# Two rounds of graph message passing over edges sorted by node

A Trainium2 kernel in raw Bass, and a series of changes to it. Each change is traced through the code, then its result is given.

The vector engine counts and ranks the edges by 128-node block, with prefix sums from the tensor engine, and Pool scatters the edge records into DRAM in that order. Each layer then runs 440 windows of 256 records through four slots: the sync engine loads records, Pool gathers node rows, the scalar and vector engines build messages and one-hot selectors, and the tensor engine sums them into PSUM banks. The vector engine adds each window's sum to the accumulator of its node block. Between the layers and at the end, loops over 49 node blocks apply the dense weights. Semaphores counted per window, slot or block order all of this by hand.

## The inputs

The reference program's inputs, by name, type and shape:

~~~text
x: float32 [6250, 160]
src: int32 [100000]
dst: int32 [100000]
edge_attr_16: float32 [100000, 16]
edge_attr_4: float32 [100000, 4]
node_vec1: float32 [6250, 1]
L0_gnn_wm000: float32 [64, 1, 64]
L0_gnn_wm011: float32 [64, 1, 32]
L0_gnn_wm101: float32 [32, 1, 32]
L0_gnn_wm110: float32 [32, 1, 64]
L0_gnn_lm0: float32 [64, 64]
L0_gnn_lm1: float32 [32, 32]
L0_gnn_wu000: float32 [64, 64, 64]
L0_gnn_wu011: float32 [64, 32, 32]
L0_gnn_wu101: float32 [32, 64, 32]
L0_gnn_wu110: float32 [32, 32, 64]
L0_gnn_lu0: float32 [64, 64]
L0_gnn_lu1: float32 [32, 32]
L1_gnn_W_ss: float32 [64, 64]
L1_gnn_W_sv: float32 [64, 32]
L1_gnn_W_vs: float32 [32, 32]
L1_gnn_W_vv: float32 [32, 64]
L1_gnn_W_rad: float32 [160, 16]
L1_gnn_b_rad: float32 [160]
L1_gnn_L_s: float32 [64, 64]
L1_gnn_L_v: float32 [32, 32]
~~~

## The kernel

This version passes the check below. Parts that the changes do not touch are left out, as marked.

~~~python
from contextlib import ExitStack
import concourse.bass as bass
from concourse import mybir
import numpy as np
P = 128
N, E = 6250, 100000
F, S, V = 160, 64, 32
NB = -(-N // P)
NBE = NB + NB % 2
NN = NB * P
EC = -(-E // P)
EN = EC * P
SW = 2 * P
SLOTS = 4
W = (EN + NB * (SW - 1)) // SW
W = -(-W // SLOTS) * SLOTS
Q = -(-W // P)
R0, R1 = 8, 32
CH = 17
PIECES = EC // CH
assert PIECES * CH == EC and PIECES % 2 == 0
A0 = F + F + 3 * S + 3 * V
HALF = A0 // 2
TW = 384
KC = -(-A0 // P)
WB, WT, WU, WF, WG, W110 = 0, KC * F, KC * F + 2 * TW, KC * F + 2 * TW + 2 * F, KC * F + 2 * TW + 4 * F, KC * F + 2 * TW + 5 * F
WS = W110 + 8 * S
C_ID, C_TRI, C_ONE, C_IOTA, C_WIN = 0, P, 2 * P, 3 * P, 4 * P
CW = 4 * P + Q
EPS = 1e-5
def program(nc, xin, rec0, rec1, key0, key1, wsmall, wscale, wbig, const, out):
    f32, i32 = mybir.dt.float32, mybir.dt.int32
    ALU, ACT, AX = mybir.AluOpType, mybir.ActivationFunctionType, mybir.AxisListType
    ds = bass.ds
    ctx = ExitStack()
    with ctx:
        ctx.enter_context(nc.allow_non_contiguous_dma(reason="short tables"))
        def sb(name, shape, dt=f32):
            return ctx.enter_context(nc.sbuf_tensor(name, shape, dt))
        def sem(name):
            return ctx.enter_context(nc.semaphore(name))
        hD = nc.dram_tensor("h_rows", [NN, F], f32).ap()
        tD = nc.dram_tensor("t_rows", [NN, TW], f32).ap()
        x2D = nc.dram_tensor("x2_rows", [NN, F], f32).ap()
        posD = [nc.dram_tensor(f"pos{l}", [P, EC], i32).ap() for l in range(2)]
        eD = [nc.dram_tensor(f"sorted{l}", [EN + SW, r], i32).ap() for l, r in ((0, R0), (1, R1))]
        tabD = [nc.dram_tensor(f"windows{l}", [2, Q * P], i32).ap() for l in range(2)]
        baseD = [nc.dram_tensor(f"bases{l}", [1, Q * P], f32).ap() for l in range(2)]
# ... lines 49 to 51 left out
        RW = 9392
# ... lines 53 to 62 left out
        ps = ctx.enter_context(nc.psum_tensor("ps", [P, 8, 512], f32))
        ident, tri, ones, iota = (cst[:, c:c + P] for c in (C_ID, C_TRI, C_ONE, C_IOTA))
        at = [0]
        def early(words):
            at[0] += words
            return acc[:, at[0] - words:at[0]]
# ... lines 69 to 73 left out
        tail = early(2 * R1).bitcast(i32)
        cnt, off, tot, incl, exc, nwin, nwi, wend, pad, mask, junk = (early(NBE) for _ in range(11))
        stats = early(NB * 6).rearrange("p (b s) -> p b s", s=6)
        mean, var, tmpn, rstd = (early(NB) for _ in range(4))
        wb_, wst, wpad, wbase = (early(Q) for _ in range(4))
        wsti, wbi = (early(Q).bitcast(i32) for _ in range(2))
        assert at[0] <= NB * A0
        in_key = [sem(f"in_key{l}") for l in range(2)]
        in_x, in_c, in_ws = sem("in_x"), sem("in_c"), sem("in_ws")
        cnt_ready, off_ready = sem("cnt_ready"), sem("off_ready")
        pos_ready, pos_stored = sem("pos_ready"), sem("pos_stored")
        tabs_ready, tabs_stored = sem("tabs_ready"), sem("tabs_stored")
        tail_ready, tail_stored = sem("tail_ready"), sem("tail_stored")
        var_ready, std_ready = sem("var_ready"), sem("std_ready")
        h_ready, h_stored = sem("h_ready"), sem("h_stored")
        acc_clear = sem("acc_clear")
        dv = sem("dv")
        dv_cnt = [sem(f"dv_cnt{l}") for l in range(2)]
        dv_rank = [sem(f"dv_rank{l}") for l in range(2)]
        dv_bn = sem("dv_bn")
        piece = [[sem(f"piece{l}{h}") for h in range(2)] for l in range(2)]
        sent = [[sem(f"sent{l}{h}") for h in range(2)] for l in range(2)]
        tab_in = sem("tab_in")
        pool_go = sem("pool_go")
        rec_in = [[sem(f"rec_in{l}{s}") for s in range(SLOTS)] for l in range(2)]
        row_in = [[sem(f"row_in{l}{s}") for s in range(SLOTS)] for l in range(2)]
        key_done = [sem(f"key_done{l}") for l in range(2)]
        scaled = [sem(f"scaled{l}") for l in range(2)]
        built = [sem(f"built{l}") for l in range(2)]
        summed = [sem(f"summed{l}") for l in range(2)]
        added = [sem(f"added{l}") for l in range(2)]
        attr_t, attr_c, gate_mm, gate_done = sem("attr_t"), sem("attr_c"), sem("gate_mm"), sem("gate_done")
        msg = sem("msg")
        wbig_in, u_x_in = sem("wbig_in"), sem("u_x_in")
        agg_c, agg_t, agg_t_sb, agg_mm, agg_sb = sem("agg_c"), sem("agg_t"), sem("agg_t_sb"), sem("agg_mm"), sem("agg_sb")
        h_t, h_t_sb, z1_mm, z1_used = sem("h_t"), sem("h_t_sb"), sem("z1_mm"), sem("z1_used")
        z0_mm, z0_prod, z0_sum = sem("z0_mm"), sem("z0_prod"), sem("z0_sum")
        g_done, g_t, g_t_sb, out_mm = sem("g_done"), sem("g_t"), sem("g_t_sb"), sem("out_mm")
        y_done, u_var, u_std, h2_done = sem("y_done"), sem("u_var"), sem("u_std"), sem("h2_done")
        h2_kept, h2_t, h2_t_sb, t_mm, t_sb = sem("h2_kept"), sem("h2_t"), sem("h2_t_sb"), sem("t_mm"), sem("t_sb")
        u_dve = sem("u_dve")
        u_t_out, u_x2_out = sem("u_t_out"), sem("u_x2_out")
        f_x_in, f_pe, f_act, f_dve, f_out = sem("f_x_in"), sem("f_pe"), sem("f_act"), sem("f_dve"), sem("f_out")
        xu = room[:, 0:SLOTS * 2 * A0].rearrange("p (s c f) -> p s c f", s=SLOTS, c=2)
        oh = room[:, SLOTS * 2 * A0:SLOTS * 2 * (A0 + P)].rearrange("p (s c f) -> p s c f", s=SLOTS, c=2)
        at[0] = 0
        def part(words):
            at[0] += words
            assert at[0] <= RW
            return room[:, at[0] - words:at[0]]
# ... lines 124 to 144 left out
        def loop(eng, n0, n1):
            return eng.Fori(n0, n1)
        block = ctx.enter_context(nc.Block())
        def send(sp, l):
            r, rec = ((R0, rec0), (R1, rec1))[l]
            sp.wait_ge(pos_stored, 16 * (l + 1))
            def one(j, h, first):
                k = j * 2 + h
                if not first:
                    sp.wait_ge(pos_stored, 16 * (l + 1))
                    sp.wait_ge(sent[l][h], j * (16 * CH))
                sp.dma_start(spos[:, h, :], posD[l][:, ds(k * CH, CH)]).then_inc(piece[l][h], 16)
                sp.dma_start(srec[:, h, 0:CH * r], rec[:, ds(k * (CH * r), CH * r)]).then_inc(piece[l][h], 16)
            for h in range(2):
                one(0, h, True)
            with loop(sp, 1, PIECES // 2) as j:
                for h in range(2):
                    one(j, h, False)
        def load_tables(sp, l):
            sp.wait_ge(tabs_stored, 48 * (l + 1))
            if l == 1:
                sp.wait_ge(added[0], W)
            sp.dma_start(tab[0:1, 0:W], tabD[l][0:1, 0:W]).then_inc(tab_in, 16)
            sp.dma_start(tab[0:1, W:2 * W], tabD[l][1:2, 0:W]).then_inc(tab_in, 16)
            sp.dma_start(base[:, :], baseD[l][0:1, 0:W].to_broadcast((P, W))).then_inc(tab_in, 16)
            sp.wait_ge(tab_in, 48 * (l + 1))
            sp.wait_ge(tail_stored, 32)
            for h in range(2):
                sp.wait_ge(sent[l][h], 16 * CH * (PIECES // 2))
        def windows(sp, l):
            r = (R0, R1)[l]
            def one(it, s, first):
                w = it * SLOTS + s
                start = sp.value_load(tab[0:1, ds(w, 1)], min_val=0, max_val=EN)
                if not first:
                    sp.wait_ge((summed[0], msg)[l], w - SLOTS + 1)
                dst = rw0[:, s, :, :].rearrange("p c r -> p (c r)") if l == 0 else rw1[:, s, :]
                sp.dma_start(dst, eD[l][ds(start, SW), :].rearrange("(p c) r -> p (c r)", c=2)).then_inc(rec_in[l][s], 16)
            for s in range(SLOTS):
                one(0, s, True)
            with loop(sp, 1, W // SLOTS) as it:
                for s in range(SLOTS):
                    one(it, s, False)
        def nodes_io(sp):
            def one(b, first):
                if not first:
                    sp.wait_ge(y_done, b)
                sp.dma_start(xb, xin[ds(b * P, P), :]).then_inc(u_x_in, 16)
                sp.wait_ge(y_done, b + 1)
                sp.dma_start(x2D[ds(b * P, P), :], y).then_inc(u_x2_out, 16)
                sp.wait_ge(t_sb, b + 1)
                sp.dma_start(tD[ds(b * P, P), :], tS).then_inc(u_t_out, 16)
            one(0, True)
            with loop(sp, 1, NB) as b:
                one(b, False)
        @block.sync
        def _(sp):
            sp.dma_start(keys.bitcast(i32), key0).then_inc(in_key[0], 16)
            sp.dma_start(cst[:, :], const).then_inc(in_c, 16)
            sp.dma_start(xs, xin.rearrange("(b p) f -> p b f", p=P)).then_inc(in_x, 16)
            sp.dma_start(ws[:, :], wsmall).then_inc(in_ws, 16)
            sp.dma_start(scl, wscale).then_inc(in_ws, 16)
            sp.wait_ge(tail_ready, 3)
# ... lines 208 to 210 left out
            for l in range(2):
                sp.wait_ge(pos_ready, l + 1)
                sp.dma_start(posD[l], posi.bitcast(i32)).then_inc(pos_stored, 16)
                sp.wait_ge(tabs_ready, l + 1)
                sp.dma_start(tabD[l][0, :].rearrange("(q p) -> p q", p=P), wsti).then_inc(tabs_stored, 16)
                sp.dma_start(tabD[l][1, :].rearrange("(q p) -> p q", p=P), wbi).then_inc(tabs_stored, 16)
                sp.dma_start(baseD[l][0, :].rearrange("(q p) -> p q", p=P), wbase).then_inc(tabs_stored, 16)
                if l == 0:
                    sp.dma_start(keys.bitcast(i32), key1).then_inc(in_key[1], 16)
                    sp.wait_ge(h_ready, 1)
                    sp.dma_start(hD.rearrange("(b p) f -> p b f", p=P), hS[:, :, :]).then_inc(h_stored, 16)
                    send(sp, 0)
            load_tables(sp, 0)
            windows(sp, 0)
            sp.wait_ge(summed[0], W)
            sp.dma_start(room[:, 0:S * S + V * V], wbig).then_inc(wbig_in, 16)
            nodes_io(sp)
            sp.wait_ge(u_t_out, 16 * NB)
            load_tables(sp, 1)
            windows(sp, 1)
            sp.wait_ge(u_x2_out, 16 * NB)
            def block_in(b, first):
                if not first:
                    sp.wait_ge(f_dve, b * 4)
                sp.dma_start(fx, x2D[ds(b * P, P), :]).then_inc(f_x_in, 16)
                sp.wait_ge(f_dve, (b + 1) * 4)
                sp.dma_start(out[ds(b * P, P), :], fo).then_inc(f_out, 16)
            sp.wait_ge(added[1], W)
            block_in(0, True)
            with loop(sp, 1, NB) as b:
                block_in(b, False)
            sp.wait_ge(f_out, 16 * NB)
        @block.gpsimd
        def _(pool):
            def scatter(l, load):
                r = (R0, R1)[l]
                def one(j, h):
                    pool.wait_ge(piece[l][h], (j + 1) * 32)
                    pool.sem_inc(pool_go, 1)
                    for k in range(CH):
                        nc.gpsimd.indirect_dma_start(
                            out=eD[l], out_offset=bass.IndirectOffsetOnAxis(ap=spos[:, h, k:k + 1], axis=0),
                            in_=srec[:, h, k * r:(k + 1) * r], in_offset=None).then_inc(sent[l][h], 16)
                if load:
                    def fetch(j, h, first):
                        k = j * 2 + h
                        if not first:
                            pool.wait_ge(sent[l][h], j * (16 * CH))
                        pool.dma_start(spos[:, h, :], posD[l][:, ds(k * CH, CH)]).then_inc(piece[l][h], 16)
                        pool.dma_start(srec[:, h, 0:CH * r], rec1[:, ds(k * (CH * r), CH * r)]).then_inc(piece[l][h], 16)
                    pool.wait_ge(pos_stored, 32)
                    for h in range(2):
                        pool.wait_ge(sent[0][h], 16 * CH * (PIECES // 2))
                    fetch(0, 0, True)
                    fetch(0, 1, True)
                    one(0, 0)
                    with loop(pool, 1, PIECES // 2) as j:
                        fetch(j, 0, False)
                        one(j - 1, 1)
                        fetch(j, 1, False)
                        one(j, 0)
                    one(PIECES // 2 - 1, 1)
                    for h in range(2):
                        pool.wait_ge(sent[l][h], 16 * CH * (PIECES // 2))
                else:
                    with loop(pool, 0, PIECES // 2) as j:
                        for h in range(2):
                            one(j, h)
            def gather(l):
                table = (hD, tD)[l]
                def one(it, s, first):
                    w = it * SLOTS + s
                    pool.wait_ge(rec_in[l][s], (it + 1) * 16)
                    if not first:
                        pool.wait_ge((summed[0], msg)[l], w - SLOTS + 1)
                    pool.sem_inc(pool_go, 1)
                    for c in range(2):
                        if l == 0:
                            dst, idx = xu[:, s, c, 0:F], rw0[:, s, c, 0:1]
                        else:
                            dst, idx = tb[:, s, c, :], rw1[:, s, c * R1:c * R1 + 1]
                        nc.gpsimd.indirect_dma_start(
                            out=dst, out_offset=None, in_=table,
                            in_offset=bass.IndirectOffsetOnAxis(ap=idx, axis=0)).then_inc(row_in[l][s], 16)
                for s in range(SLOTS):
                    one(0, s, True)
                with loop(pool, 1, W // SLOTS) as it:
                    for s in range(SLOTS):
                        one(it, s, False)
            scatter(0, False)
            pool.wait_ge(h_stored, 16)
            gather(0)
            scatter(1, True)
            pool.wait_ge(u_t_out, 16 * NB)
            pool.wait_ge(u_x2_out, 16 * NB)
            gather(1)
        @block.vector
        def _(dve):
            v = nc.vector
            class Steps:
                def __init__(self, s, start=0):
                    self.s, self.n, self.start = s, 0, start
                def inc(self, ins):
                    self.n += 1
                    ins.then_inc(self.s, 1)
                def link(self, ins):
                    self.inc(ins)
                    dve.wait_ge(self.s, self.start + self.n)
            c = Steps(dv)
            c.inc(v.memset(tail, 0))
            dve.wait_ge(dv, 1)
            for k in (1, R0 + 1, R1 + 1):
                v.memset(tail[:, k:k + 1], 2 * NN).then_inc(tail_ready, 1)
            def ranks(l):
                dve.wait_ge(in_key[l], 16)
                if l:
                    dve.wait_ge(pos_stored, 16)
                    dve.wait_ge(tabs_stored, 48)
                c.link(v.tensor_scalar(blki.bitcast(i32), keys.bitcast(i32), 7, None, ALU.arith_shift_right))
                c.link(v.tensor_copy(blkf, blki.bitcast(i32)))
                v.memset(junk[:, 2:3], 0.0).then_inc(dv_cnt[l], 1)
                with loop(dve, 0, NBE) as b:
                    dve.wait_ge(dv_cnt[l], b + 1)
                    v.tensor_scalar(eq[0], blkf, iota[:, ds(b, 1)], 0.0, ALU.is_equal, ALU.add,
                                    accum_out=cnt[:, ds(b, 1)]).then_inc(dv_cnt[l], 1)
                dve.wait_ge(dv_cnt[l], NBE + 1)
                c.inc(v.memset(junk[:, 0:1], 0.0))
                dve.wait_ge(dv, c.n)
                v.memset(junk[:, 0:1], 0.0).then_inc(cnt_ready, 1)
                dve.wait_ge(off_ready, l + 1)
                c.link(v.tensor_copy(tot, ps[:, 0, 64:64 + NBE]))
                c.link(v.tensor_tensor_scan(incl, ones[:, 0:NBE], tot, 0.0, ALU.mult, ALU.add))
                c.link(v.tensor_tensor(exc, incl, tot, ALU.subtract))
                c.link(v.tensor_tensor(off, exc, ps[:, 0, 0:NBE], ALU.add))
                c.link(v.tensor_scalar(off, off, -1.0, None, ALU.add))
                v.tensor_scalar(eq[0], blkf, iota[:, 0:1], None, ALU.is_equal).then_inc(dv_rank[l], 1)
                with loop(dve, 0, NBE // 2) as j:
                    for h in range(2):
                        b = j * 2 + h
                        n = j * 6 + h * 3 + 1
                        dve.wait_ge(dv_rank[l], n)
                        v.tensor_tensor_scan(run[h], ones[:, 0:1].to_broadcast((P, EC)), eq[h], off[:, ds(b, 1)],
                                             ALU.mult, ALU.add).then_inc(dv_rank[l], 1)
                        dve.wait_ge(dv_rank[l], n + 1)
                        v.tensor_scalar(eq[1 - h], blkf, iota[:, ds(b + 1, 1)], None, ALU.is_equal).then_inc(dv_rank[l], 1)
                        v.copy_predicated(rank, eq[h].bitcast(i32), run[h]).then_inc(dv_rank[l], 1)
                dve.wait_ge(dv_rank[l], 3 * NBE + 1)
                v.tensor_copy(posi.bitcast(i32), rank).then_inc(pos_ready, 1)
                c.link(v.tensor_scalar(nwin, tot, float(SW - 1), None, ALU.add))
                c.link(v.tensor_copy(nwi.bitcast(i32), nwin))
                c.link(v.tensor_scalar(nwi.bitcast(i32), nwi.bitcast(i32), SW.bit_length() - 1, None, ALU.arith_shift_right))
                c.link(v.tensor_copy(nwin, nwi.bitcast(i32)))
                c.link(v.tensor_tensor_scan(wend, ones[:, 0:NBE], nwin, 0.0, ALU.mult, ALU.add))
                c.link(v.scalar_tensor_tensor(pad, nwin, float(SW), tot, ALU.mult, ALU.subtract))
                for q in range(Q):
# ... lines 366 to 375 left out
                c.link(v.tensor_copy(wbi, wb_))
                v.memset(junk[:, 1:2], 0.0).then_inc(tabs_ready, 1)
            dve.wait_ge(in_c, 16)
            ranks(0)
# ... lines 380 to 396 left out
            def over(a):
                return a.rearrange("p (b o) -> p b o", o=1).to_broadcast((P, NB, F))
# ... lines 399 to 401 left out
            ranks(1)
            dve.wait_ge(pos_stored, 32)
            dve.wait_ge(tabs_stored, 96)
            dve.wait_ge(tail_stored, 32)
            dve.wait_ge(h_ready, 1)
            c.link(v.memset(acc[:, :], 0.0))
            dve.wait_ge(tab_in, 48)
            def products(it, s):
                dve.wait_ge(row_in[0][s], (it + 1) * 32)
                w = it * SLOTS + s
                dve.wait_ge(key_done[0], w + 1)
                for cc in range(2):
                    v.tensor_scalar(oh[:, s, cc, :], iota, base[:, ds(w, 1)], keyf[:, s, cc:cc + 1],
                                    ALU.add, ALU.is_equal).then_inc(built[0], 1)
                rr = rw0[:, s, :, 2:5].bitcast(f32)
                x0r = xu[:, s, :, 2 * F:2 * F + 3 * S].rearrange("p c (k u) -> p c k u", k=3)
                v.tensor_tensor(x0r, xu[:, s, :, 0:S].rearrange("p c (o u) -> p c o u", o=1).to_broadcast((P, 2, 3, S)),
                                rr.rearrange("p c (k o) -> p c k o", o=1).to_broadcast((P, 2, 3, S)), ALU.mult).then_inc(built[0], 1)
                x1r = xu[:, s, :, 2 * F + 3 * S:A0].rearrange("p c (u k) -> p c u k", k=3)
                v.tensor_tensor(x1r, xu[:, s, :, S:F].rearrange("p c (u k) -> p c u k", k=3),
                                rr.rearrange("p c (o k) -> p c o k", o=1).to_broadcast((P, 2, V, 3)), ALU.mult).then_inc(built[0], 1)
            def add(l, w, s, first):
                blk = dve.value_load(tab[0:1, ds(w + W, 1)], min_val=0, max_val=NB - 1)
                dve.wait_ge(summed[l], w + 1)
                if not first:
                    dve.wait_ge(added[l], w)
                if l == 0:
                    a = acc[:, ds(blk * A0, A0)].rearrange("p (j f) -> p j f", j=2)
                    t = ps[:, 2 * (s % 2):2 * (s % 2) + 2, 0:HALF]
                else:
                    a, t = acc1[:, ds(blk * F, F)], ps[:, s % 2, 0:F]
                v.tensor_tensor(a, a, t, ALU.add).then_inc(added[l], 1)
# ... lines 434 to 443 left out
            U_DVE = 28
            def node(b, first):
# ... lines 446 to 450 left out
                if not first:
                    dve.wait_ge(u_t_out, b * 16)
                gv, g2v = (t.rearrange("p (u w) -> p u w", u=V) for t in (g, g2))
                for k in range(3):
# ... lines 455 to 504 left out
            with loop(dve, 1, NB) as b:
                node(b, False)
            dve.wait_ge(tab_in, 96)
            dve.wait_ge(h2_kept, NB)
            c.link(v.memset(acc1, 0.0))
            def messages(it, s, first):
# ... lines 511 to 513 left out
                if not first:
                    dve.wait_ge(summed[1], w - 1)
                for cc in range(2):
                    v.tensor_scalar(oh1[:, t2, cc, :], iota, base[:, ds(w, 1)], keyf[:, s, cc:cc + 1],
                                    ALU.add, ALU.is_equal).then_inc(built[1], 1)
                dve.wait_ge(row_in[1][s], (it + 1) * 32)
                dve.wait_ge(scaled[1], (w + 1) * 2)
                n0 = w * 10
                ev = [[rw1[:, s, cc * R1 + 3 + d:cc * R1 + 4 + d].bitcast(f32) for d in range(3)] for cc in range(2)]
                for k, (d, o, n, t) in enumerate(((0, 0, S + V, F + S), (1, V, S + V, F), (2, V, S, F + 160), (2, S + 2 * V, V, F + S))):
                    for cc in range(2):
                        if k in (1, 2):
                            dve.wait_ge(built[1], n0 + 2 + 2 * (k - 1) + cc + 1)
                        m = mg[:, t2, cc, o:o + n]
                        v.scalar_tensor_tensor(m, tb[:, s, cc, t:t + n], ev[cc][d], m, ALU.mult, ALU.add).then_inc(built[1], 1)
                dve.wait_ge(gate_done, w + 1)
                dve.wait_ge(built[1], n0 + 10)
                m = mg[:, t2, :, :].rearrange("p c f -> p (c f)")
                v.tensor_tensor(m, m, gt[:, t2, :], ALU.mult).then_inc(msg, 1)
            for s in range(SLOTS):
                messages(0, s, s < 2)
# ... lines 535 to 541 left out
            dve.wait_ge(added[1], W)
            def last(b, first):
                n = Steps(f_dve, b * 4)
                if not first:
# ... lines 546 to 562 left out
        def _(act):
# ... lines 564 to 566 left out
            def dist(it, s, first):
                w = it * SLOTS + s
                act.wait_ge(rec_in[0][s], (it + 1) * 16)
                if not first:
                    act.wait_ge(built[0], (w - SLOTS + 1) * 4)
                a.activation(keyf[:, s, :], rw0[:, s, :, 1:2].rearrange("p c o -> p (c o)"), ACT.Copy).then_inc(key_done[0], 1)
                act.wait_ge(row_in[0][s], (it + 1) * 32)
                for cc in range(2):
                    a.activation(xu[:, s, cc, F:2 * F], xu[:, s, cc, 0:F], ACT.Copy,
                                 scale=rw0[:, s, cc, 5:6].bitcast(f32)).then_inc(scaled[0], 1)
            for s in range(SLOTS):
                dist(0, s, True)
# ... lines 579 to 609 left out
            node(0, True)
            with loop(act, 1, NB) as b:
                node(b, False)
            def gates(it, s, first):
                w = it * SLOTS + s
                t2 = s % 2
                act.wait_ge(rec_in[1][s], (it + 1) * 16)
                if not (first and s < SLOTS):
                    act.wait_ge(msg, w - SLOTS + 1)
                a.activation(keyf[:, s, :], rw1[:, s, :].rearrange("p (c r) -> p c r", c=2)[:, :, 1:2].rearrange("p c o -> p (c o)"),
                             ACT.Copy).then_inc(key_done[1], 1)
                act.wait_ge(attr_t, w + 1)
                if not (first and s < 2):
                    act.wait_ge(gate_mm, w - 1)
                a.activation(atr[0:2 * R1, t2, :], ps[0:2 * R1, 4 + t2, 0:P], ACT.Copy).then_inc(attr_c, 1)
                if not (first and s < 2):
                    act.wait_ge(msg, w - 1)
                act.wait_ge(gate_mm, w + 1)
                a.activation(gt[:, t2, :].rearrange("p (c f) -> p c f", c=2), ps[:, 2 + 4 * t2:4 + 4 * t2, 0:F], ACT.Sigmoid).then_inc(gate_done, 1)
                if not (first and s < 2):
                    act.wait_ge(summed[1], w - 1)
                act.wait_ge(row_in[1][s], (it + 1) * 32)
                for cc in range(2):
                    a.activation(mg[:, t2, cc, :], tb[:, s, cc, 0:F], ACT.Copy,
                                 scale=rw1[:, s, cc * R1 + 2:cc * R1 + 3].bitcast(f32)).then_inc(scaled[1], 1)
            for s in range(SLOTS):
                gates(0, s, True)
            with loop(act, 1, W // SLOTS) as it:
                for s in range(SLOTS):
                    gates(it, s, False)
            with loop(act, 0, NB) as b:
                act.wait_ge(f_pe, b * 2 + 1)
                a.activation(fT[:, 0:P], ps[:, 5, 0:P], ACT.Copy)
                a.activation(fT[0:V, P:2 * P], ps[0:V, 5, P:2 * P], ACT.Copy).then_inc(f_act, 1)
        @block.tensor
        def _(pe):
            t = nc.tensor
            def flip(dst, src):
                return t.matmul(dst, src, ident, start=True, stop=True)
            pe.wait_ge(in_c, 16)
            for l in range(2):
                pe.wait_ge(cnt_ready, l + 1)
                t.matmul(ps[:, 0, 0:NBE], tri, cnt, start=True, stop=True)
                t.matmul(ps[:, 0, 64:64 + NBE], ones, cnt, start=True, stop=True).then_inc(off_ready, 1)
            def sums(it, s, first):
                w = it * SLOTS + s
                pe.wait_ge(built[0], (w + 1) * 4)
                pe.wait_ge(scaled[0], (w + 1) * 2)
                if not (first and s < 2):
                    pe.wait_ge(added[0], w - 1)
                for cc in range(2):
                    for j in range(2):
                        last = t.matmul(ps[:, 2 * (s % 2) + j, 0:HALF], oh[:, s, cc, :],
                                        xu[:, s, cc, j * HALF:(j + 1) * HALF], start=(cc == 0), stop=(cc == 1))
                last.then_inc(summed[0], 1)
            for s in range(SLOTS):
                sums(0, s, True)
# ... lines 667 to 671 left out
            def node(b, first):
# ... lines 673 to 675 left out
                for k in range(KC):
                    n = min(P, A0 - k * P)
                    last = flip(ps[0:n, 5 + k // 4, (k % 4) * P:(k % 4) * P + P], ab[:, k * P:k * P + n])
                last.then_inc(agg_t, 1)
                pe.wait_ge(agg_t_sb, b + 1)
                for k in range(KC):
                    n = min(P, A0 - k * P)
                    last = t.matmul(ps[:, 7, 0:F], aT[0:n, k * P:(k + 1) * P], ws[0:n, WB + k * F:WB + (k + 1) * F],
                                    start=(k == 0), stop=(k == KC - 1))
                last.then_inc(agg_mm, 1)
                pe.wait_ge(agg_sb, b + 1)
                flip(ps[:, 5, 0:P], cat)
# ... lines 688 to 690 left out
                for half, lo in ((0, S), (1, 0)):
                    if half:
                        pe.wait_ge(z1_used, b * 2 + 1)
                    for j in range(2):
                        last = t.matmul(ps[:, 3 + j, :], catT[lo:lo + S, :], w1x1[lo:lo + S, j * 512:(j + 1) * 512],
                                        start=True, stop=True)
                    last.then_inc(z1_mm, 1)
                for j in range(9):
                    if j < 8:
# ... lines 700 to 707 left out
                    if j == 0:
                        pe.wait_ge(g_done, b + 1)
                        for k in range(8):
                            last = flip(ps[:, 5 + k // 4, (k % 4) * P:(k % 4) * P + P], g[:, k * P:(k + 1) * P])
                        last.then_inc(g_t, 1)
                t.matmul(ps[:, 7, 256 + S:256 + F], hT[:, 0:P], ws[:, WU + S:WU + F], start=True, stop=False)
                t.matmul(ps[:, 7, 256 + S:256 + F], hT[0:V, P:2 * P], ws[0:V, WU + F + S:WU + 2 * F], start=False, stop=True)
# ... lines 715 to 717 left out
                for k in range(8):
                    last = t.matmul(ps[:, 7, 256:256 + S], gT[:, k * P:(k + 1) * P], ws[:, W110 + k * S:W110 + (k + 1) * S],
                                    start=False, stop=(k == 7))
                last.then_inc(out_mm, 1)
                pe.wait_ge(h2_done, b + 1)
                flip(ps[:, 5, 0:P], hb[:, 0:P])
                flip(ps[0:V, 5, P:2 * P], hb[:, P:F]).then_inc(h2_t, 1)
                pe.wait_ge(h2_t_sb, b + 1)
                t.matmul(ps[:, 6, 0:TW], hT[:, 0:P], ws[:, WT:WT + TW], start=True, stop=False)
                t.matmul(ps[:, 6, 0:TW], hT[0:V, P:2 * P], ws[0:V, WT + TW:WT + 2 * TW], start=False, stop=True).then_inc(t_mm, 1)
            node(0, True)
            with loop(pe, 1, NB) as b:
                node(b, False)
            def gate(it, s, first):
                w = it * SLOTS + s
                t2 = s % 2
                pe.wait_ge(rec_in[1][s], (it + 1) * 16)
                if not (first and s < 2):
                    pe.wait_ge(attr_c, w - 1)
                flip(ps[0:2 * R1, 4 + t2, 0:P], rw1[:, s, :].bitcast(f32)).then_inc(attr_t, 1)
                pe.wait_ge(attr_c, w + 1)
                if not (first and s < 2):
                    pe.wait_ge(gate_done, w - 1)
                for cc in range(2):
                    k = slice(cc * R1, (cc + 1) * R1)
                    last = t.matmul(ps[:, 2 + 4 * t2 + cc, 0:F], atr[k, t2, :], ws[k, WG:WG + F], start=True, stop=True)
                last.then_inc(gate_mm, 1)
            def sums1(w, s, first):
                pe.wait_ge(msg, w + 1)
                if not (first and s < 2):
                    pe.wait_ge(added[1], w - 1)
                for cc in range(2):
                    last = t.matmul(ps[:, s % 2, 0:F], oh1[:, s % 2, cc, :], mg[:, s % 2, cc, :],
                                    start=(cc == 0), stop=(cc == 1))
                last.then_inc(summed[1], 1)
            pe.wait_ge(t_sb, NB)
            for s in range(SLOTS):
                gate(0, s, True)
                if s:
                    sums1(s - 1, s - 1, True)
            with loop(pe, 1, W // SLOTS) as it:
                for s in range(SLOTS):
                    gate(it, s, False)
                    sums1(it * SLOTS + s - 1, (s - 1) % SLOTS, False)
            sums1(W - 1, SLOTS - 1, False)
            def last_block(b, first):
                pe.wait_ge(f_dve, b * 4 + 3)
                if not first:
                    pe.wait_ge(f_act, b)
                flip(ps[:, 5, 0:P], fh[:, 0:P])
                flip(ps[0:V, 5, P:2 * P], fh[:, P:F]).then_inc(f_pe, 1)
                pe.wait_ge(f_act, b + 1)
                t.matmul(ps[:, 7, 0:F], fT[:, 0:P], ws[:, WF:WF + F], start=True, stop=False)
                t.matmul(ps[:, 7, 0:F], fT[0:V, P:2 * P], ws[0:V, WF + F:WF + 2 * F], start=False, stop=True).then_inc(f_pe, 1)
            pe.wait_ge(gate_done, W)
            last_block(0, True)
            with loop(pe, 1, NB) as b:
                last_block(b, False)
_ORDER = ["x", "rec0", "rec1", "key0", "key1", "wsmall", "wscale", "wbig", "const"]
def constants():
    c = np.zeros((P, CW), np.float32)
    c[:, C_ID:C_ID + P] = np.eye(P)
    c[:, C_TRI:C_TRI + P] = np.triu(np.ones((P, P)), 1)
    c[:, C_ONE:C_ONE + P] = 1.0
    c[:, C_IOTA:C_IOTA + P] = np.arange(P)
    c[:, C_WIN:C_WIN + Q] = np.arange(Q * P).reshape(Q, P).T
    return c
def place(ws, w000, w011, w101, w110, lm0, lm1, m000, m011, m101, m110, lu0, lu1, ss, sv, vs, vv, rad, bias, ls, lv):
    full = np.zeros((KC * P, F), np.float32)
    full[0:S, 0:S] = lm0
# ... lines 788 to 795 left out
    def two(at, m, n):
        ws[:, at:at + n] = m[0:P]
        ws[0:V, at + n:at + 2 * n] = m[P:F]
# ... lines 799 to 823 left out
def kernel(**inputs):
# ... lines 825 to 861 left out
    args = [nc.dram_tensor(f"in_{n}", arrays[n].shape, _mybir.dt.from_np(arrays[n].dtype), kind="ExternalInput").ap()
            for n in _ORDER]
    o = nc.dram_tensor("out_0", (NN, F), _mybir.dt.float32, kind="ExternalOutput").ap()
# ... lines 865 to 868 left out
~~~

## The check

Each version is built for the chip and then run in the instruction-level simulator with its race detector on. The run must end, and the outputs must be finite and agree with the reference within bounds. A version can fail by a data race (a PSUM bank conflict among them), a semaphore race, a deadlock, NaN or inf, wrong values, a read of memory that it has not written, or a refusal by the build. The simulator fills memory that was never written with NaN and refuses most reads of bytes that still belong to an earlier tile.

## Change 1, to the kernel above

~~~diff
--- before.py
+++ after.py
@@ -328,12 +328,11 @@
                     dve.wait_ge(tabs_stored, 48)
                 c.link(v.tensor_scalar(blki.bitcast(i32), keys.bitcast(i32), 7, None, ALU.arith_shift_right))
                 c.link(v.tensor_copy(blkf, blki.bitcast(i32)))
-                v.memset(junk[:, 2:3], 0.0).then_inc(dv_cnt[l], 1)
                 with loop(dve, 0, NBE) as b:
-                    dve.wait_ge(dv_cnt[l], b + 1)
+                    dve.wait_ge(dv_cnt[l], b)
                     v.tensor_scalar(eq[0], blkf, iota[:, ds(b, 1)], 0.0, ALU.is_equal, ALU.add,
                                     accum_out=cnt[:, ds(b, 1)]).then_inc(dv_cnt[l], 1)
-                dve.wait_ge(dv_cnt[l], NBE + 1)
+                dve.wait_ge(dv_cnt[l], NBE)
                 c.inc(v.memset(junk[:, 0:1], 0.0))
                 dve.wait_ge(dv, c.n)
                 v.memset(junk[:, 0:1], 0.0).then_inc(cnt_ready, 1)
~~~

The change drops the `memset` that primed `dv_cnt[l]` in `ranks` and lowers by one the counts awaited inside and after the counting loop. Two things are to be checked: whether each `tensor_scalar` in the loop starts only after the previous one has finished with `eq[0]` and `cnt`, and whether the wait for `NBE` on `dv_cnt[l]` covers every column of `cnt` before `cnt_ready` is raised.

Inside the loop, `dv_cnt[l]` is raised by the `tensor_scalar` of each trip, once on completion, and each `l` has its own semaphore. When trip `b` waits, exactly `b` such increments exist, and `dve.wait_ge(dv_cnt[l], b)` asks for all of them. No trip therefore writes `eq[0]` or `cnt` before the previous one has finished. Trip 0 asks for 0 and passes, and the two `c.link` lines above it have already waited for `blkf`. At `l = 1`, `ranks(0)` has waited for 3 * 50 + 1 = 151 on `dv_rank[0]`, which closes its uses of `eq`, and for `off_ready`, raised by the later of the two matmuls that read `cnt`.

`NB` is 49 and `NBE` is 50, so the loop makes 50 trips and 50 increments. `dve.wait_ge(dv_cnt[l], NBE)` passes when all 50 columns are written. The `memset` that raises `cnt_ready` is issued behind that wait, and `pe` waits for it before both matmuls. The dropped `memset` wrote `junk[:, 2:3]`, which neither the loop nor those matmuls read.

Verdict: it passes the check.

Result: the version passed the check.

## Change 2, on top of change 1

~~~diff
--- before.py
+++ after.py
@@ -624,7 +624,7 @@
                 if not (first and s < 2):
                     act.wait_ge(msg, w - 1)
                 act.wait_ge(gate_mm, w + 1)
-                a.activation(gt[:, t2, :].rearrange("p (c f) -> p c f", c=2), ps[:, 2 + 4 * t2:4 + 4 * t2, 0:F], ACT.Sigmoid).then_inc(gate_done, 1)
+                a.activation(gt[:, t2, :], ps[:, 6 + t2, 0:2 * F], ACT.Sigmoid).then_inc(gate_done, 1)
                 if not (first and s < 2):
                     act.wait_ge(summed[1], w - 1)
                 act.wait_ge(row_in[1][s], (it + 1) * 32)
@@ -739,7 +739,7 @@
                     pe.wait_ge(gate_done, w - 1)
                 for cc in range(2):
                     k = slice(cc * R1, (cc + 1) * R1)
-                    last = t.matmul(ps[:, 2 + 4 * t2 + cc, 0:F], atr[k, t2, :], ws[k, WG:WG + F], start=True, stop=True)
+                    last = t.matmul(ps[:, 6 + t2, cc * F:(cc + 1) * F], atr[k, t2, :], ws[k, WG:WG + F], start=True, stop=True)
                 last.then_inc(gate_mm, 1)
             def sums1(w, s, first):
                 pe.wait_ge(msg, w + 1)
~~~

The change puts both gate matmuls of a window side by side in bank `6 + t2` of `ps`, and the sigmoid in `gates` reads them as one run of `2 * F` columns. Two things are to be checked: whether the first matmul's columns keep their values through the second's `start=True`, and whether banks 6 and 7 have no other user left when `gate` writes them.

With `F` at 160, the first matmul writes columns 0 to 159 and the second 160 to 319 of a 512-column bank. A start clears written-bits, not data, and neither matmul accumulates further, so the second's `start=True` leaves the first's values alone.

`gate` begins behind `pe.wait_ge(t_sb, NB)`. Its transposes use banks 4 and 5, `sums1` uses 0 and 1, and `last_block` takes bank 7 behind `pe.wait_ge(gate_done, W)`. The remaining users of the bank are the two matmuls themselves and the sigmoid, which waits for `gate_mm`.

`k` is `slice(cc * R1, (cc + 1) * R1)` with `R1` 32, so the stationary `atr[k, t2, :]` starts at partition 0, then at 32. These are different row tiles, which the Trainium skill ("TensorE: Matmul & The Clock Gate") describes as running concurrently. Nothing waits between the two, and `gate_mm` is raised only after the second. Both write all 128 partitions of bank 6 in window 0. The Trainium skill ("PSUM — Partial Sum Buffer") states that two row tiles of one tiling mode writing one bank and quadrant collide, with an error or wrong sums on the chip.

Verdict: it fails with a data race.

Result: the version failed with a data race.

~~~text
PsumBankConflict: PSUM bank conflict (core 0): PE WRITE(ps) and the earlier PE WRITE(ps) both use PSUM bank 6, partitions 0-31, and nothing orders them: the earlier instruction is PE instruction #4559 and engine PE is only synchronized with PE instructions through #4558. PSUM collision: two Tensor Engine matmuls from different row tiles (stationary operands at SBUF partitions 0 and 32, tiling mode 32x128) write the same PSUM bank quadrant (partitions 0-127 and 0-127) without ordering. The PE array runs different row tiles of one tiling mode concurrently; on trn2 this is NRT error 1004 (PSUM_COLLISION) at 4 or more fp32 columns per matmul and silently wrong sums at 1-2 columns. Order the two with a semaphore wait, or put them on different banks. (neuron-cc's scheduler fences such pairs, in a pass concourse does not run; Tile serializes the accesses to each PSUM bank.)
[cut]
~~~

## Change 3, on top of change 1

~~~diff
--- before.py
+++ after.py
@@ -280,10 +280,13 @@
                 table = (hD, tD)[l]
                 def one(it, s, first):
                     w = it * SLOTS + s
+                    pool.wait_ge(h_stored, 16) if l == 0 else pool.wait_ge(u_t_out, 16 * NB)
                     pool.wait_ge(rec_in[l][s], (it + 1) * 16)
                     if not first:
-                        pool.wait_ge((summed[0], msg)[l], w - SLOTS + 1)
-                    pool.sem_inc(pool_go, 1)
+                        if l == 0:
+                            pool.wait_ge(summed[0], w - SLOTS + 1)
+                        else:
+                            pool.wait_ge(msg, w - SLOTS + 1)
                     for c in range(2):
                         if l == 0:
                             dst, idx = xu[:, s, c, 0:F], rw0[:, s, c, 0:1]
@@ -624,7 +627,7 @@
                 if not (first and s < 2):
                     act.wait_ge(msg, w - 1)
                 act.wait_ge(gate_mm, w + 1)
-                a.activation(gt[:, t2, :].rearrange("p (c f) -> p c f", c=2), ps[:, 2 + 4 * t2:4 + 4 * t2, 0:F], ACT.Sigmoid).then_inc(gate_done, 1)
+                a.activation(gt[:, t2, :].rearrange("p (c f) -> p c f", c=2), ps[:, 2 + t2:7 + t2:4, 0:F], ACT.Sigmoid).then_inc(gate_done, 1)
                 if not (first and s < 2):
                     act.wait_ge(summed[1], w - 1)
                 act.wait_ge(row_in[1][s], (it + 1) * 32)
@@ -739,7 +742,7 @@
                     pe.wait_ge(gate_done, w - 1)
                 for cc in range(2):
                     k = slice(cc * R1, (cc + 1) * R1)
-                    last = t.matmul(ps[:, 2 + 4 * t2 + cc, 0:F], atr[k, t2, :], ws[k, WG:WG + F], start=True, stop=True)
+                    last = t.matmul(ps[:, 2 + 4 * cc + t2, 0:F], atr[k, t2, :], ws[k, WG:WG + F], start=True, stop=True)
                 last.then_inc(gate_mm, 1)
             def sums1(w, s, first):
                 pe.wait_ge(msg, w + 1)
~~~

The change adds a table wait to `gather`, splits its reuse wait by `l`, drops its `pool_go` increment, and moves each window's two gate results to banks `2 + t2` and `6 + t2`. Two things are to be checked: whether the indirect DMAs of `gather` still start only after all the waits before them, and whether the slice `2 + t2:7 + t2:4` names the banks that `gate` fills, in `cc` order.

In Pool's stream the table wait, the wait on `rec_in[l][s]` and the reuse wait all precede the two `indirect_dma_start` calls. The Trainium skill ("DMA: Bandwidth & Descriptors") puts every semaphore wait on the issuing sequencer, before dispatch, so the increment that stood between held nothing back. The test on `l` selects the semaphore that the tuple selected, and `w - SLOTS + 1` covers windows 0 to `w - 4`, the slot's last tenant. The table counts, 16 and 16 * 49 = 784, are awaited ahead of each `gather` too, so they open no circle.

`gate` writes bank `2 + 4 * cc + t2`: 2 then 6 for `t2 = 0`, 3 then 7 for `t2 = 1`. The slice is 2:7:4, banks 2 and 6, or 3:8:4, banks 3 and 7, so `gt` receives `cc` 0 and 1 in order. The two row tiles of a window write different banks. `gate_mm` is raised by the second matmul, and matmuls complete in program order. `gate_done` at `w - 1` guards the return to a bank two windows later.

Verdict: it passes the check.

Result: the version passed the check.

## Change 4, on top of change 3

~~~diff
--- before.py
+++ after.py
@@ -94,7 +94,6 @@
         piece = [[sem(f"piece{l}{h}") for h in range(2)] for l in range(2)]
         sent = [[sem(f"sent{l}{h}") for h in range(2)] for l in range(2)]
         tab_in = sem("tab_in")
-        pool_go = sem("pool_go")
         rec_in = [[sem(f"rec_in{l}{s}") for s in range(SLOTS)] for l in range(2)]
         row_in = [[sem(f"row_in{l}{s}") for s in range(SLOTS)] for l in range(2)]
         key_done = [sem(f"key_done{l}") for l in range(2)]
@@ -245,8 +244,8 @@
             def scatter(l, load):
                 r = (R0, R1)[l]
                 def one(j, h):
+                    pool.wait_ge(pos_stored, 16 * (l + 1))
                     pool.wait_ge(piece[l][h], (j + 1) * 32)
-                    pool.sem_inc(pool_go, 1)
                     for k in range(CH):
                         nc.gpsimd.indirect_dma_start(
                             out=eD[l], out_offset=bass.IndirectOffsetOnAxis(ap=spos[:, h, k:k + 1], axis=0),
@@ -627,7 +626,7 @@
                 if not (first and s < 2):
                     act.wait_ge(msg, w - 1)
                 act.wait_ge(gate_mm, w + 1)
-                a.activation(gt[:, t2, :].rearrange("p (c f) -> p c f", c=2), ps[:, 2 + t2:7 + t2:4, 0:F], ACT.Sigmoid).then_inc(gate_done, 1)
+                a.activation(gt[:, t2, :].rearrange("p (c f) -> p c f", c=2), ps[:, 2 + 4 * t2:4 + 4 * t2, 0:F], ACT.Sigmoid).then_inc(gate_done, 1)
                 if not (first and s < 2):
                     act.wait_ge(summed[1], w - 1)
                 act.wait_ge(row_in[1][s], (it + 1) * 32)
@@ -742,7 +741,7 @@
                     pe.wait_ge(gate_done, w - 1)
                 for cc in range(2):
                     k = slice(cc * R1, (cc + 1) * R1)
-                    last = t.matmul(ps[:, 2 + 4 * cc + t2, 0:F], atr[k, t2, :], ws[k, WG:WG + F], start=True, stop=True)
+                    last = t.matmul(ps[:, 2 + 4 * t2 + cc, 0:F], atr[k, t2, :], ws[k, WG:WG + F], start=True, stop=True)
                 last.then_inc(gate_mm, 1)
             def sums1(w, s, first):
                 pe.wait_ge(msg, w + 1)
~~~

The change removes the semaphore `pool_go`, replaces its increment in `scatter` by an earlier wait on `pos_stored`, and returns the gate results to adjacent banks. Two things are to be checked: whether the indirect DMAs of `scatter` start only after `piece[l][h]` shows `spos` and `srec` loaded, and whether `gate` and `gates` name the same two banks for each `t2`.

Load `j` of half `h` is two DMAs, one into `spos[:, h, :]` and one into `srec[:, h, 0:CH * r]`, each adding 16 to `piece[l][h]`. `send` and `fetch` start load `j` only once `sent[l][h]` has reached `j * (16 * CH)`, which is 272 for each earlier load, so no later load can fill the count early. `(j + 1) * 32` therefore needs both DMAs of load `j` in full. That wait stands directly ahead of the 17 indirect DMAs, and the sequencer serves it before dispatching them. The added wait asks `pos_stored` for 16 or 32, counts that `send` and Pool's loading path also require before their first load, so it closes no circle. `gather` in the version it starts from no longer increments `pool_go`, so both of Pool's uses are gone with the declaration.

`gate` writes bank `2 + 4 * t2 + cc`: 2 and 3 for `t2 = 0`, 6 and 7 for `t2 = 1`. The sigmoid reads `2 + 4 * t2:4 + 4 * t2`, which is 2:4 or 6:8, the same two banks in `cc` order.

Verdict: it passes the check.

Result: the version passed the check.

## Change 5, to the kernel above

~~~diff
--- before.py
+++ after.py
@@ -280,10 +280,13 @@
                 table = (hD, tD)[l]
                 def one(it, s, first):
                     w = it * SLOTS + s
-                    pool.wait_ge(rec_in[l][s], (it + 1) * 16)
+                    arrived, used = (it + 1) * 16, w - SLOTS + 1
                     if not first:
-                        pool.wait_ge((summed[0], msg)[l], w - SLOTS + 1)
-                    pool.sem_inc(pool_go, 1)
+                        arrived, used = pool.snap(arrived), pool.snap(used)
+                    pool.wait_ge(h_stored, 16) if l == 0 else pool.wait_ge(u_t_out, 16 * NB)
+                    pool.wait_ge(rec_in[l][s], arrived)
+                    if not first:
+                        pool.wait_ge((summed[0], msg)[l], used)
                     for c in range(2):
                         if l == 0:
                             dst, idx = xu[:, s, c, 0:F], rw0[:, s, c, 0:1]
~~~

The change snaps the two counts that `gather` awaits in its loop, adds a wait on `h_stored` or `u_t_out`, and drops the `pool_go` increment. Two things are to be checked: whether the snapped `arrived` and `used` hold the values of the current `it` and `s` at their waits, and whether both indirect DMAs start only after every wait without the increment between.

`windows` raises `rec_in[l][s]` by 16 for each load of slot `s`, one load a trip, so `(it + 1) * 16` is the count at which the current trip's records have landed. `w - SLOTS + 1` counts windows 0 to `w - 4`, the last of which held the same slot. For `it = 0` both are plain integers and `used` is not awaited. In the loop the two `pool.snap` calls are part of the body of `one`, which stands there once for each `s`, so every one of the 109 trips takes new values. At `it = 1`, `s = 0`, they are 32 and 1: the second load of slot 0, and window 0 finished.

The three waits and then the two indirect DMAs follow one another in Pool's stream. A semaphore wait is served by the issuing sequencer before it dispatches the DMA, so each row fetch has its indices in `rw0` or `rw1`, its table and its free slot. The increment of `pool_go` came after the waits and added no condition. `h_stored` at 16 and `u_t_out` at 784 are also awaited ahead of the matching `gather`, so the repeats pass at once.

Verdict: it passes the check.

Result: the version passed the check.

## Change 6, to the kernel above

~~~diff
--- before.py
+++ after.py
@@ -177,7 +177,15 @@
                 w = it * SLOTS + s
                 start = sp.value_load(tab[0:1, ds(w, 1)], min_val=0, max_val=EN)
                 if not first:
-                    sp.wait_ge((summed[0], msg)[l], w - SLOTS + 1)
+                    done = w - SLOTS + 1
+                    counts = [sp.snap(n) for n in ((done * 4, done * 2) if l == 0 else (done,))]
+                    sp.wait_ge(tab_in, 48 * (l + 1))
+                    if l == 0:
+                        sp.wait_ge(built[0], counts[0])
+                        sp.wait_ge(scaled[0], counts[1])
+                    else:
+                        sp.wait_ge(msg, counts[0])
+                        sp.wait_ge(attr_t, counts[0])
                 dst = rw0[:, s, :, :].rearrange("p c r -> p (c r)") if l == 0 else rw1[:, s, :]
                 sp.dma_start(dst, eD[l][ds(start, SW), :].rearrange("(p c) r -> p (c r)", c=2)).then_inc(rec_in[l][s], 16)
             for s in range(SLOTS):
~~~

The change makes `windows` await `built[0]` and `scaled[0]`, or `msg` and `attr_t`, through snapped counts in place of `summed[0]` or `msg`, and repeats the wait on `tab_in`. Two things are to be checked: whether those counts cover every reader of the slot's `rw0` or `rw1`, the gather's indices included, before the refill, and whether `start` and the snapped counts are each right for window `w`.

In layer 0 a slot of `rw0` is read by Pool's gather (column 0), by `dist` (columns 1 and 5) and by `products` (columns 2 to 4). `products` raises `built[0]` 4 times a window, after waiting for `row_in[0][s]`, both gathers landed, and for `key_done[0]`, column 1 copied. `dist` raises `scaled[0]` twice. With `done` equal to `w - 3`, `done * 4` and `done * 2` cover windows 0 to `w - 4`, the old tenant included. `sums` reads `oh` and `xu`, which the refill leaves alone. In layer 1 `msg` comes after waits on `row_in[1][s]`, `scaled[1]` and the ten `built[1]` steps that hold the `ev` reads. The key copy precedes the scalings in the scalar engine's strict FIFO queue, and `attr_t` counts PE's transpose.

Each call loads `start` from `tab[0:1, ds(w, 1)]`, behind the wait on `tab_in` in `load_tables`. The snaps are separate values taken in the loop body on every trip. At `it = 1`, `s = 0`, `w` is 4 and the layer 0 counts are 4 and 2: exactly window 0.

Verdict: it passes the check.

Result: the version passed the check.

## Change 7, on top of change 1

~~~diff
--- before.py
+++ after.py
@@ -624,7 +624,7 @@
                 if not (first and s < 2):
                     act.wait_ge(msg, w - 1)
                 act.wait_ge(gate_mm, w + 1)
-                a.activation(gt[:, t2, :].rearrange("p (c f) -> p c f", c=2), ps[:, 2 + 4 * t2:4 + 4 * t2, 0:F], ACT.Sigmoid).then_inc(gate_done, 1)
+                a.activation(gt[:, t2, :], ps[:, 6 + t2, 0:2 * F], ACT.Sigmoid).then_inc(gate_done, 1)
                 if not (first and s < 2):
                     act.wait_ge(summed[1], w - 1)
                 act.wait_ge(row_in[1][s], (it + 1) * 32)
@@ -739,7 +739,7 @@
                     pe.wait_ge(gate_done, w - 1)
                 for cc in range(2):
                     k = slice(cc * R1, (cc + 1) * R1)
-                    last = t.matmul(ps[:, 2 + 4 * t2 + cc, 0:F], atr[k, t2, :], ws[k, WG:WG + F], start=True, stop=True)
+                    last = t.matmul(ps[:, 2 + 4 * cc + t2, 0:F], atr[k, t2, :], ws[k, WG:WG + F], start=True, stop=True)
                 last.then_inc(gate_mm, 1)
             def sums1(w, s, first):
                 pe.wait_ge(msg, w + 1)
~~~

The change makes the sigmoid in `gates` read `2 * F` columns of bank `6 + t2`, and the gate matmuls write to bank `2 + 4 * cc + t2`. Two things are to be checked: whether the banks written by `gate` have no other user left at that point, and whether the two matmuls together fill exactly the columns of `ps` that the sigmoid reads into `gt`.

`gate` writes bank `2 + 4 * cc + t2`: 2 and 6 for even windows, 3 and 7 for odd ones. It begins behind `pe.wait_ge(t_sb, NB)`. Its transposes use banks 4 and 5, `sums1` uses 0 and 1, and `last_block` takes bank 7 behind `pe.wait_ge(gate_done, W)`. The two row tiles of a window are in different banks, so no other user meets these writes.

`F` is 160, and each matmul fills columns 0 to 159 of its own bank. The sigmoid reads `ps[:, 6 + t2, 0:2 * F]`, columns 0 to 319 of one bank, of which `gate` has written only the first half. In window 1 the bank is 7. There the printed lines of `node` have filled columns 0 to 159 and 256 to 415, and columns 160 to 255 lie between. The sigmoid asks for them and reads memory without a written value.

A second fault is that the first half of `gt` takes the gates of `cc = 1`, while bank `2 + t2` goes unread. Those wrong values would show only in the outputs, after the read in window 1.

Verdict: it reads memory that it has not written, or goes out of bounds.

Result: the version read memory that it had not written, or went out of bounds.

~~~text
RuntimeError: Attempt to read data for psum tensor ps (id: 1) accessed memory that's partially uninitialized
~~~

## Change 8, to the kernel above

~~~diff
--- before.py
+++ after.py
@@ -176,8 +176,14 @@
             def one(it, s, first):
                 w = it * SLOTS + s
                 start = sp.value_load(tab[0:1, ds(w, 1)], min_val=0, max_val=EN)
-                if not first:
-                    sp.wait_ge((summed[0], msg)[l], w - SLOTS + 1)
+                sp.wait_ge(tab_in, 48 * (l + 1))
+                if not first:
+                    if l == 0:
+                        sp.wait_ge(built[0], (w - SLOTS + 1) * 4)
+                        sp.wait_ge(scaled[0], (w - SLOTS + 1) * 2)
+                    else:
+                        sp.wait_ge(msg, w - SLOTS + 1)
+                        sp.wait_ge(attr_t, w - SLOTS + 1)
                 dst = rw0[:, s, :, :].rearrange("p c r -> p (c r)") if l == 0 else rw1[:, s, :]
                 sp.dma_start(dst, eD[l][ds(start, SW), :].rearrange("(p c) r -> p (c r)", c=2)).then_inc(rec_in[l][s], 16)
             for s in range(SLOTS):
~~~

The change adds a wait on `tab_in` to every call of `one` in `windows`, and awaits `built[0]` and `scaled[0]`, or `msg` and `attr_t`, before a slot is refilled. Two things are to be checked: whether those counts cover every reader of the old records in `rw0` or `rw1`, and whether the refill DMA starts only after all waits, with `start` still the value for `w`.

The DMA of `windows` overwrites slot `s`, last filled for window `w - 4`. In layer 0 the counts `(w - SLOTS + 1) * 4` and `(w - SLOTS + 1) * 2` equal 4 and 2 for each window up to `w - 4`. The 4 of `built[0]` are the two selectors and two products of `products`, which starts after `row_in[0][s]` shows both gathers, and with them the index reads, complete, and after `key_done[0]`. The 2 of `scaled[0]` are the scalings that read column 5. Every read of the old `rw0` is thus ahead of the refill. `xu` stays guarded by the gather's own wait on `summed[0]`. In layer 1 `msg` follows the gathers, the scalings and the `ev` products, the key copy precedes the scalings in a strict FIFO queue, and `attr_t` covers the transpose.

`load_tables` adds 3 * 16 = 48 to `tab_in` per layer and awaits it before `windows`, so `value_load` reads a filled `tab` and the new wait passes at once. Each call loads its own `start`, and the waits only test counts. The sequencer serves them before dispatching the DMA.

Verdict: it passes the check.

Result: the version passed the check.

## Change 9, to the kernel above

~~~diff
--- before.py
+++ after.py
@@ -245,8 +245,9 @@
             def scatter(l, load):
                 r = (R0, R1)[l]
                 def one(j, h):
-                    pool.wait_ge(piece[l][h], (j + 1) * 32)
-                    pool.sem_inc(pool_go, 1)
+                    arrived = (j + 1) * 32 if isinstance(j, int) else pool.snap((j + 1) * 32)
+                    pool.wait_ge(pos_stored, 16 * (l + 1))
+                    pool.wait_ge(piece[l][h], arrived)
                     for k in range(CH):
                         nc.gpsimd.indirect_dma_start(
                             out=eD[l], out_offset=bass.IndirectOffsetOnAxis(ap=spos[:, h, k:k + 1], axis=0),
~~~

The change snaps the count that `scatter` awaits on `piece[l][h]` when `j` is a loop value, adds a wait on `pos_stored`, and drops the `pool_go` increment. Two things are to be checked: whether `arrived` is right for every call, `one(j - 1, 1)` included, and whether the indirect DMAs start only after `spos` and `srec` are loaded, with no increment between.

One load of half `h` raises `piece[l][h]` by 32, 16 for `spos` and 16 for `srec`, so load `j` is complete at `(j + 1) * 32`. With `l = 0` the argument is the loop's `j`, snapped in the body on each of 23 trips. With `l = 1`, `one(0, 0)` has an integer and waits for 32. In trip `j`, `one(j - 1, 1)` snaps `j * 32`, the total after loads 0 to `j - 1` of half 1, and `one(j, 0)` snaps `(j + 1) * 32` after `fetch(j, 0, False)` and `fetch(j, 1, False)`. The closing call has the integer 22 and waits for 736, all 23 loads of half 1.

Load `j` starts only when `sent[l][h]` shows `j * 272`, so no later load adds to a count that is being awaited, and a reached count means both buffers are full. The wait on `piece[l][h]` is directly ahead of the indirect DMAs, and the issuing sequencer serves it before dispatch, with or without an increment between. `pos_stored` at `16 * (l + 1)` is a count that both loading paths require before load 0, so it delays nothing further.

Verdict: it passes the check.

Result: the version passed the check.
